# Rescheduling the start-up, statistics, normalisation and gate-transpose work of the fused RNN and MoE kernel across TensorE, VectorE and GpSimd

A Trainium2 kernel in raw Bass, reviewed for correctness before it was run.

## The reference

~~~python
import numpy as np
import jax
import jax.numpy as jnp
def _softmax(x, axis=-1):
    return jax.nn.softmax(x, axis=axis)
def _gelu(x):
    return jax.nn.gelu(x, approximate=True)
def _silu(x):
    return jax.nn.silu(x)
def _sigmoid(x):
    return jax.nn.sigmoid(x)
def _layernorm(x, axis=-1, eps=1e-05):
    m = jnp.mean(x, axis=axis, keepdims=True)
    v = jnp.var(x, axis=axis, keepdims=True)
    return (x - m) / jnp.sqrt(v + eps)
def _scatter_add(tgt, idx, src, axis=0):
    return tgt.at[idx].add(src)
def _segment_sum(src, seg, n):
    return jax.ops.segment_sum(src, seg, n)
kernel_name = 'mk_adaln_ffn_d1_seqx_r8_c1958a'
def setup_inputs(seed: int=0):
    np.random.seed(seed)
    _w = jnp.asarray
    def _rec_inputs():
        import jax
        import jax.numpy as jnp
        _rk = jax.random.key(seed)
        x = -0.000125 + 0.9999 * jax.random.normal(jax.random.fold_in(_rk, 1), (32, 32, 128), jnp.float32)
        _lenS = 32 - jax.random.randint(jax.random.fold_in(_rk, 7), (32,), 0, max(1, 32 // 4) + 1, jnp.int32)
        _lenS2 = 32 - jax.random.randint(jax.random.fold_in(_rk, 8), (32,), 0, max(1, 32 // 4) + 1, jnp.int32)
        cond_1024 = -0.00493535 + 1.00056 * jax.random.normal(jax.random.fold_in(_rk, 11), (32, 128), jnp.float32)
        return (x, cond_1024)
    x, cond_1024 = _rec_inputs()
    def _L0_cond_setup():
        import jax, jax.numpy as jnp
        import numpy as np
        N, T, D, H = (64, 64, 128, 128)
        key = jax.random.key(seed)
        k1, k2, k3, k4 = jax.random.split(key, 4)
        x = jax.random.normal(k1, (N, T, D), dtype=jnp.float32)
        h0 = jax.random.normal(k2, (N, H), dtype=jnp.float32)
        Wx = jax.random.normal(k3, (D, H), dtype=jnp.float32) / jnp.sqrt(jnp.float32(D))
        Wh = jax.random.normal(k4, (H, H), dtype=jnp.float32) / jnp.sqrt(jnp.float32(H))
        b = jnp.zeros((H,), dtype=jnp.float32)
        return {'x': x, 'h0': h0, 'Wx': Wx, 'Wh': Wh, 'b': b}
    _L0_cond_all = _L0_cond_setup()
    _L0_cond_in = {k: v for k, v in _L0_cond_all.items() if k in ('Wx', 'Wh', 'b')}
    del _L0_cond_all
    def _L0_ffn_setup():
        import jax, jax.numpy as jnp
        import numpy as np
        H = 128
        I = 128
        E = 16
        K = 4
        LIMIT = 7.0
        ALPHA = 1.702
        EPS = 1e-05
        key = jax.random.key(seed)
        ks = jax.random.split(key, 8)
        x = jax.random.normal(ks[0], (2, 64, H), dtype=jnp.float32)
        norm_scale = jnp.ones((H,), dtype=jnp.float32)
        wg = jax.random.normal(ks[1], (H, E), dtype=jnp.float32) * 0.02
        bg = jax.random.normal(ks[2], (E,), dtype=jnp.float32) * 0.02
        w1 = jax.random.normal(ks[3], (E, H, 2 * I), dtype=jnp.float32) * 0.02
        b1 = jax.random.normal(ks[4], (E, 2 * I), dtype=jnp.float32) * 0.02
        w2 = jax.random.normal(ks[5], (E, I, H), dtype=jnp.float32) * 0.02
        b2 = jax.random.normal(ks[6], (E, H), dtype=jnp.float32) * 0.02
        return {'x': x, 'norm_scale': norm_scale, 'wg': wg, 'bg': bg, 'w1': w1, 'b1': b1, 'w2': w2, 'b2': b2}
    _L0_ffn_all = _L0_ffn_setup()
    _L0_ffn_in = {k: v for k, v in _L0_ffn_all.items() if k in ('norm_scale', 'wg', 'bg', 'w1', 'b1', 'w2', 'b2')}
    del _L0_ffn_all
    return {'x': x, 'cond_1024': cond_1024, 'L0_cond_Wx': _L0_cond_in['Wx'], 'L0_cond_Wh': _L0_cond_in['Wh'], 'L0_cond_b': _L0_cond_in['b'], 'L0_ffn_norm_scale': _L0_ffn_in['norm_scale'], 'L0_ffn_wg': _L0_ffn_in['wg'], 'L0_ffn_bg': _L0_ffn_in['bg'], 'L0_ffn_w1': _L0_ffn_in['w1'], 'L0_ffn_b1': _L0_ffn_in['b1'], 'L0_ffn_w2': _L0_ffn_in['w2'], 'L0_ffn_b2': _L0_ffn_in['b2']}
def reference(x, cond_1024, L0_cond_Wx, L0_cond_Wh, L0_cond_b, L0_ffn_norm_scale, L0_ffn_wg, L0_ffn_bg, L0_ffn_w1, L0_ffn_b1, L0_ffn_w2, L0_ffn_b2):
    import jax
    import jax.numpy as jnp
    def _L0_cond_ref(x, h0, Wx, Wh, b):
        import jax, jax.numpy as jnp
        import numpy as np
        N, T, D, H = (64, 64, 128, 128)
        xw = jnp.einsum('ntd,dh->nth', x, Wx) + b
        def step(prev_h, xw_t):
            next_h = jnp.tanh(xw_t + prev_h @ Wh)
            return (next_h, next_h)
        _, hs = jax.lax.scan(step, h0, jnp.swapaxes(xw, 0, 1))
        return jnp.swapaxes(hs, 0, 1)
    def _L0_ffn_ref(x, norm_scale, wg, bg, w1, b1, w2, b2):
        import jax, jax.numpy as jnp
        import numpy as np
        H = 128
        I = 128
        E = 16
        K = 4
        LIMIT = 7.0
        ALPHA = 1.702
        EPS = 1e-05
        shape = x.shape
        xf = x.reshape(-1, shape[-1])
        xn = xf * jax.lax.rsqrt(jnp.mean(xf * xf, axis=-1, keepdims=True) + EPS) * norm_scale
        logits = xn @ wg + bg
        vals, idx = jax.lax.top_k(logits, K)
        gates = jax.nn.softmax(vals, axis=-1)
        gate_full = jnp.einsum('tke,tk->te', jax.nn.one_hot(idx, E, dtype=gates.dtype), gates)
        h = jnp.einsum('th,ehd->etd', xn, w1) + b1[:, None, :]
        a = jnp.minimum(h[..., ::2], LIMIT)
        b = jnp.clip(h[..., 1::2], -LIMIT, LIMIT)
        s = a * jax.nn.sigmoid(ALPHA * a) * (b + 1.0)
        y = jnp.einsum('eti,eih->eth', s, w2) + b2[:, None, :]
        t = jnp.einsum('eth,te->th', y, gate_full)
        return x + t.reshape(shape)
    x = x + _L0_ffn_ref(_L0_cond_ref(x, cond_1024, L0_cond_Wx, L0_cond_Wh, L0_cond_b), L0_ffn_norm_scale, L0_ffn_wg, L0_ffn_bg, L0_ffn_w1, L0_ffn_b1, L0_ffn_w2, L0_ffn_b2)
    return x
_drawn_inputs = setup_inputs
def setup_inputs(seed=0):
    import zlib
    import numpy as np
    out = dict(_drawn_inputs(seed))
    spreads = {'L0_cond_b': (0.0, 0.1), 'L0_ffn_norm_scale': (1.0, 0.6)}
    factors = {'L0_ffn_wg': 4.586,
     'L0_ffn_bg': 8.0,
     'L0_ffn_w1': 4.882,
     'L0_ffn_b1': 8.0,
     'L0_ffn_w2': 4.819,
     'L0_ffn_b2': 6.78}
    for name, (base, spread) in spreads.items():
        noise = np.random.default_rng([zlib.crc32(name.encode()), seed]).standard_normal(out[name].shape)
        drawn = base * np.exp(spread * noise) if base else spread * noise
        out[name] = jnp.asarray(drawn.astype(out[name].dtype))
    for name, factor in factors.items():
        out[name] = (out[name] * factor).astype(out[name].dtype)
    return out
~~~

## The kernel before

This version passed the check below.

Parts that the change does not touch are left out, as marked.

~~~python
import concourse.bass as bass
from concourse import mybir
from contextlib import ExitStack
def adaln_rnn_moe_kernel(nc, x, cond, wx, wh, b, norm_scale, wg, bg, w1, b1, w2, b2, out):
    F32 = mybir.dt.float32
    F32R = mybir.dt.float32r
    U32 = mybir.dt.uint32
    ALU = mybir.AluOpType
    ACT = mybir.ActivationFunctionType
    AX = mybir.AxisListType
    N, T, D = x.shape
    E, H, I2 = w1.shape
    P = 128
    W = 512
    K = 4
    LIMIT, EPS = 7.0, 1e-05
    TL = P // N
    NT = N * T // P
    NG = 4
    EG = E // NG
    NP = E // 2
    HI, LO, HI2 = 0, 32, 64
    CHUNKS = [2, 2, 4]
    NC = len(CHUNKS)
    TILE0 = [sum(CHUNKS[:c]) for c in range(NC + 1)]
    EXPERTS = [W // (n * P) for n in CHUNKS]
    UNIT0 = [sum(E // r for r in EXPERTS[:c]) for c in range(NC + 1)]
    NU = UNIT0[NC]
    WARM, WARM_START, WARM_STEP = 512, 9, 2
    LAG = 3
    SUM_DEPTH = 5
    GROUP0 = list(range(CHUNKS[0])) + list(range(CHUNKS[0], NT + 1, 2))
    XW_TILES = W // P
    NQ = NT // 2
    PW = 2 * P
    STEP_SLOTS = 2
    W1_AT = 2
    HEAD = TL * CHUNKS[0]
    STATS = [None] + [(TL * 2 * (q + 1) - 1 - HEAD) // STEP_SLOTS + 1 for q in range(1, NQ)]
    ROUTE, RSTD, GATES, GATES_T = [[None] + [v + k for v in STATS[1:]] for k in (1, 2, 3, 4)]
    ROWS_OUT = [UNIT0[c + 1] + LAG + 2 for c in range(NC - 1)] + [None]
    ctx = ExitStack()
    with ctx:
        def sb(name, shape, dt=F32):
            return ctx.enter_context(nc.sbuf_tensor(name, shape, dt))
        def pb(name):
            return ctx.enter_context(nc.psum_tensor(name, [P, W], F32))
        def sem(name):
            return ctx.enter_context(nc.semaphore(name))
        rows = sb("rows", [N + 2, D])
        wx_sb = sb("wx_sb", [D, H])
        wh_sb = sb("wh_sb", [H, H])
        x_sb = sb("x_sb", [N, T, D])
# ... lines 54 to 78 left out
        w2_lo = sb("w2_lo", [P, E, H], F32R)
        xT = sb("xT", [D, NT * P])
        hT = sb("hT", [H, (T + 1) * N])
        xh = sb("xh", [H, NT * P])
# ... lines 83 to 85 left out
        xn_lo = sb("xn_lo", [H, NT * P], F32R)
        meansq = sb("meansq", [P, NT])
        rstd = sb("rstd", [P, NT])
        raw = sb("raw", [P, NT, E])
        logits = sb("logits", [P, NT, E])
        top = sb("top", [P, NT, 8])
# ... lines 92 to 169 left out
        stored = sem("stored")
        dve_chain = sem("dve_chain")
        pool_chain = sem("pool_chain")
        block = ctx.enter_context(nc.Block())
# ... lines 174 to 176 left out
        def cols(c):
            return slice(TILE0[c] * P, TILE0[c + 1] * P)
        def hcols(c):
            return slice(N + TILE0[c] * P, N + TILE0[c + 1] * P)
        def tiles(c):
            return slice(TILE0[c], TILE0[c + 1])
        def group_tiles(g):
            return range(GROUP0[g], GROUP0[g + 1])
        def group_cols(g, at=0):
            return slice(at + GROUP0[g] * P, at + GROUP0[g + 1] * P)
        def last_group(c):
            return GROUP0.index(TILE0[c + 1]) - 1
        def pair_tiles(q):
            return range(2 * q, 2 * q + 2)
        def pair_group(q):
            return GROUP0.index(2 * q + 2) - 1
        def first_pair(c):
            return TILE0[c] // 2
        def unit(u):
            c = max(k for k in range(NC) if UNIT0[k] <= u)
            return c, (u - UNIT0[c]) * EXPERTS[c], EXPERTS[c]
        def part(c, k):
            return slice(k * CHUNKS[c] * P, (k + 1) * CHUNKS[c] * P)
        def width(u):
            c, e0, r = unit(u)
            return r * CHUNKS[c] * P
        def gate_bank(u):
            return psM if u == NU - 1 else psG
        def steps_at(u, slot):
            t = HEAD + STEP_SLOTS * u + slot
            return [t] if slot < STEP_SLOTS and t < T else []
        def step_psum(t):
            if t < TL:
                return psY[:, t * N:(t + 1) * N]
            k = t % (TL * XW_TILES)
            return psR[:, k * N:(k + 1) * N]
        def at(table, v):
            return [k for k, w in enumerate(table) if w is not None and w == v]
        def psM_turn(what):
            order = ["rows", "b1"] + [(k, g) for g in range(last_group(0) + 1) for k in ("stats", "rstd")]
            order.append(("gates", 0))
            later = []
            for q in range(1, NQ):
                g = pair_group(q)
                later += [(STATS[q], 1, ("stats", g)), (RSTD[q], 1, ("rstd", g)), (GATES_T[q], 3, ("gates", q))]
            later += [(ROWS_OUT[c], 4, ("out", c)) for c in range(NC - 1)]
            order += [k[2] for k in sorted(later, key=lambda k: k[:2])]
            return order.index(what) + 1
        @block.sync
        def _(sp):
            sp.dma_start(rows[0:N, :], cond).then_inc(rows_loaded, 16)
            sp.dma_start(x_sb[:, 0:TL, :], x[:, 0:TL, :]).then_inc(x0_loaded, 16)
            sp.dma_start(rows[N:N + 1, :], b.rearrange("(a n) -> a n", a=1)).then_inc(rows_loaded, 16)
            sp.dma_start(rows[N + 1:N + 2, :], norm_scale.rearrange("(a n) -> a n", a=1)).then_inc(rows_loaded, 16)
            sp.dma_start(x_sb[:, TL:T, :], x[:, TL:T, :]).then_inc(x_loaded, 16)
            sp.dma_start(wg_sb[:, :], wg).then_inc(wg_loaded, 16)
            for g in range(NG):
# ... lines 234 to 240 left out
            for r in (HI, LO, HI2):
                sp.dma_start(b2_sb[r:r + E, :], b2).then_inc(b2_loaded, 16)
            for c in range(NC):
                if c < NC - 1:
                    sp.wait_ge(m_read, psM_turn(("out", c)))
                else:
                    sp.wait_ge(rows_ready, 2)
                for s in range(TL):
                    sp.dma_start(out_v[s][:, tiles(c), :], y_sb[s * N:(s + 1) * N, tiles(c), :]).then_inc(stored, 16)
            sp.wait_ge(stored, 16 * TL * NC)
        @block.gpsimd
        def _(pool):
            chain = [0]
            def link(ins):
                chain[0] += 1
                ins.then_inc(pool_chain, 1)
                pool.wait_ge(pool_chain, chain[0])
            pool.dma_start(wx_sb[:, :], wx).then_inc(wx_loaded, 16)
            pool.dma_start(wh_sb[:, :], wh).then_inc(wh_loaded, 16)
# ... lines 260 to 271 left out
            def power_rstd(g):
                ts = group_tiles(g)
                pool.wait_ge(m_read, psM_turn(("stats", g)))
                nc.gpsimd.tensor_tensor(rstd[:, ts.start:ts.stop], meansq[:, ts.start:ts.stop],
                                        neg_half[:, :].to_broadcast([P, len(ts)]), ALU.pow).then_inc(rstd_ready, 1)
            def power_expo(q):
                tq = slice(2 * q, 2 * q + 2)
                pool.wait_ge(top_ready, q + 1)
                chain[0] += 1
                nc.gpsimd.tensor_tensor(expo[:, tq, 1:K], euler[:, :, :], diff[:, tq, 1:K],
                                        ALU.pow).then_inc(pool_chain, 1)
            def place_expo(q):
                pool.wait_ge(pool_chain, chain[0])
                pool.wait_ge(index_ready, q + 1)
                for j in pair_tiles(q):
                    last = nc.gpsimd.tensor_tensor(hot[:, j, :, :], hot[:, j, :, :],
                                                   expo[:, j:j + 1, :].to_broadcast([P, E, K]), ALU.mult)
                last.then_inc(hot_ready, 1)
            def xn_low(g):
                pool.wait_ge(xn_hi_ready, g - CHUNKS[0] + 1)
                nc.gpsimd.tensor_tensor(xn_lo[:, group_cols(g)], xn[:, group_cols(g)],
                                        xn_hi[:, group_cols(g)].bitcast(F32), ALU.subtract).then_inc(xn_ready, 1)
# ... lines 294 to 298 left out
            def add_residuals(q):
                qc = slice(q * PW, (q + 1) * PW)
                pool.wait_ge(step_done, 2 * TL * (q + 1))
                pool.wait_ge(xT_ready, 3)
                nc.gpsimd.tensor_tensor(xh[:, qc], xT[:, qc], hT[:, N + q * PW:N + (q + 1) * PW],
                                        ALU.add).then_inc(xh_ready, 1)
            power_rstd(0)
            power_rstd(1)
            w2_low(0)
            power_expo(0)
            place_expo(0)
            w2_low(1)
            w2_low(2)
            for v in range(NU + 1):
                for q in at(ROUTE, v - 1):
                    place_expo(q)
                if 1 <= v <= NU - 1:
                    u = v - 1
                    pool.wait_ge(hi_done, u + 1)
                    if u >= SUM_DEPTH:
                        pool.wait_ge(y_mm, u - SUM_DEPTH + 1)
                    w = width(u)
                    nc.gpsimd.tensor_tensor(act_lo[:, u % SUM_DEPTH, 0:w], actg[:, u % 3, 0:w],
                                            act_hi[:, u % SUM_DEPTH, 0:w].bitcast(F32),
                                            ALU.subtract).then_inc(lo_done, 1)
                for q in at(STATS, v):
                    power_rstd(pair_group(q))
                if v + 3 < NP:
                    w2_low(v + 3)
                for q in at(ROUTE, v):
                    power_expo(q)
                for q in at(RSTD, v):
                    xn_low(pair_group(q))
                for q in at(GATES, v):
                    if q == 1:
                        add_residuals(0)
                    add_residuals(q)
        @block.scalar
        def _(acte):
            acte.wait_ge(ident_ready, 1)
            nc.scalar.activation(act[:, 0, 0:1], zeros[:, 0:1], ACT.Gelu_apprx_sigmoid)
            def tanh(t):
                acte.wait_ge(step_mm, t + 1)
                nc.scalar.activation(hT[:, (t + 1) * N:(t + 2) * N], step_psum(t), ACT.Tanh,
                                     bias=b_col[:, 0:1]).then_inc(step_done, 1)
# ... lines 344 to 352 left out
            def square(g):
                acte.wait_ge(step_done, TL * GROUP0[g + 1])
                nc.scalar.activation(sq[:, group_cols(g)], hT[:, group_cols(g, N)], ACT.Square).then_inc(sq_ready, 1)
            def copy_gates(q):
                m = psM_turn(("gates", q))
                acte.wait_ge(m_mm, m)
                nc.scalar.activation(gT[:, q * PW:(q + 1) * PW], psM[:, 0:PW], ACT.Copy).then_inc(m_read, 1)
            def copy_rows(c):
                m = psM_turn(("out", c))
                acte.wait_ge(m_mm, m)
                nc.scalar.activation(y_sb[:, tiles(c), :].rearrange("p j d -> p (j d)"), psM[:, 0:CHUNKS[c] * P],
                                     ACT.Copy).then_inc(m_read, 1)
            def act_high(u):
                acte.wait_ge(actg_done, u + 1)
# ... lines 367 to 369 left out
                nc.scalar.activation(act_hi[:, u % SUM_DEPTH, 0:w], actg[:, u % 3, 0:w], ACT.Copy).then_inc(hi_done, 1)
            acte.wait_ge(m_read, psM_turn("rows"))
            for t in range(HEAD):
                tanh(t)
# ... lines 374 to 384 left out
            for u in range(NU):
                for q in at(GATES_T, u - 1):
                    copy_gates(q)
                for c in at(ROWS_OUT, u - 1):
                    copy_rows(c)
                c, e0, r = unit(u)
                if u == 0:
                    acte.wait_ge(m_read, psM_turn("b1"))
                acte.wait_ge(a_mm, u + 1)
                if u >= 2:
# ... lines 395 to 409 left out
                for t in steps_at(u, 1):
                    tanh(t)
                for q in at(STATS, u + 1):
                    square(pair_group(q))
                if u >= 1:
                    act_high(u - 1)
# ... lines 416 to 419 left out
            nc.scalar.activation(y_sb[:, NT - 4:NT - 2, :].rearrange("p j d -> p (j d)"), psA[0][:, 0:PW],
                                 ACT.Copy).then_inc(rows_ready, 1)
        @block.vector
        def _(dve):
            chain = [0]
            def link(ins):
                chain[0] += 1
                ins.then_inc(dve_chain, 1)
                dve.wait_ge(dve_chain, chain[0])
            def stats(g):
                ts = group_tiles(g)
                n = len(ts)
                early = g < CHUNKS[0]
                dve.wait_ge(m_mm, psM_turn(("stats", g)))
                nc.vector.tensor_scalar(meansq[:, ts.start:ts.stop], psM[:, 0:n], 1.0 / H, EPS, ALU.mult,
                                        ALU.add).then_inc(m_read if early else dve_chain, 1)
                if not early:
                    chain[0] += 1
                else:
                    dve.wait_ge(raw_mm, g + 1)
                bank = psB[0] if early else psM
                nc.vector.tensor_copy(raw[:, ts.start:ts.stop, :], bank[:, 16:16 + n * E]
                                      .rearrange("p (j e) -> p j e", e=E)).then_inc(raw_read if early else m_read, 1)
            def normalise(g):
                m = psM_turn(("rstd", g))
                dve.wait_ge(m_mm, m)
                nc.vector.scalar_tensor_tensor(xn[:, group_cols(g)], hT[:, group_cols(g, N)], b_col[:, 1:2],
                                               psM[:, 0:len(group_tiles(g)) * P], ALU.mult, ALU.mult).then_inc(m_read, 1)
                dve.wait_ge(m_read, m)
                hi = nc.vector.tensor_copy(xn_hi[:, group_cols(g)], xn[:, group_cols(g)])
                if g >= CHUNKS[0]:
                    hi.then_inc(xn_hi_ready, 1)
                    return
                link(hi)
                nc.vector.tensor_tensor(xn_lo[:, group_cols(g)], xn[:, group_cols(g)],
                                        xn_hi[:, group_cols(g)].bitcast(F32), ALU.subtract).then_inc(xn_ready, 1)
            def mark(ins):
                chain[0] += 1
                ins.then_inc(dve_chain, 1)
            def settled():
                dve.wait_ge(dve_chain, chain[0])
            def route_logits(q):
                dve.wait_ge(rstd_ready, pair_group(q) + 1)
                for j in pair_tiles(q):
                    last = nc.vector.scalar_tensor_tensor(logits[:, j, :], raw[:, j, :], rstd[:, j:j + 1], bg_sb[:, :],
                                                          ALU.mult, ALU.add)
                mark(last)
            def route_top(q):
                settled()
                for j in pair_tiles(q):
                    last = nc.vector.max(top[:, j, :], logits[:, j, :])
                mark(last)
            def route_index(q):
                settled()
                ts = slice(2 * q, 2 * q + 2)
                nc.vector.tensor_tensor(diff[:, ts, :], top[:, ts, 0:K], top[:, ts, 0:1].to_broadcast([P, 2, K]),
                                        ALU.subtract).then_inc(top_ready, 1)
                for j in pair_tiles(q):
                    last = nc.vector.max_index(top_i[:, j, :], top[:, j, :], logits[:, j, :])
                mark(last)
# ... lines 480 to 482 left out
            def route_hot(q):
                settled()
                for j in pair_tiles(q):
                    last = nc.vector.tensor_tensor(
                        hot[:, j, :, :], iota_e[:, :].rearrange("p (e o) -> p e o", o=1).to_broadcast([P, E, K]),
                        top_f[:, j:j + 1, :].to_broadcast([P, E, K]), ALU.is_equal)
                last.then_inc(index_ready, 1)
            def gates_sum(q):
                dve.wait_ge(hot_ready, q + 1)
                ts = slice(2 * q, 2 * q + 2)
                nc.vector.tensor_reduce(gate_sum[:, ts, :], hot[:, ts, :, :], AX.X, ALU.add)
                mark(nc.vector.tensor_reduce(den[:, ts], expo[:, ts, :], AX.X, ALU.add))
# ... lines 495 to 509 left out
            def gates_low(q):
                settled()
                ts = slice(2 * q, 2 * q + 2)
                nc.vector.tensor_tensor(gate_parts[:, ts, LO:LO + E], gates[:, ts, :],
                                        gate_parts[:, ts, HI:HI + E].bitcast(F32),
                                        ALU.subtract).then_inc(parts_ready, 1)
            def copy_gates(q):
                m = psM_turn(("gates", q))
                dve.wait_ge(m_mm, m)
                nc.vector.tensor_copy(gT[:, q * PW:(q + 1) * PW], psM[:, 0:PW]).then_inc(m_read, 1)
            def w1_low(p):
                pe_ = slice(2 * p, 2 * p + 2)
                for a in range(2):
# ... lines 523 to 526 left out
            def round_b2():
# ... lines 528 to 533 left out
                nc.vector.tensor_tensor(b2_rows[HI2:HI2 + E, :], b2_sb[HI2:HI2 + E, :],
                                        b2_hi[HI2:HI2 + E, :].bitcast(F32), ALU.subtract).then_inc(b2_rows_ready, 1)
            def add_h(c):
                dve.wait_ge(y_mm, UNIT0[c + 1])
                dve.wait_ge(xh_ready, first_pair(c + 1))
                nc.vector.tensor_tensor(yT[:, cols(c)], xh[:, cols(c)], psY[:, 0:CHUNKS[c] * P],
                                        ALU.add).then_inc(yT_ready, 1)
            nc.vector.memset(warm[:, :], 0.0).then_inc(warm_ready, 1)
            nc.vector.memset(b2_rows[:, :].bitcast(F32), 0.0)
            dve.wait_ge(m_mm, psM_turn("rows"))
            nc.vector.tensor_copy(hT[:, 0:N], psM[:, 0:N])
            nc.vector.tensor_copy(b_col[:, :], psM[:, N:N + 2]).then_inc(m_read, 1)
            dve.wait_ge(x_t, 1)
            nc.vector.tensor_copy(xT[:, 0:P], psB[0][:, 0:P]).then_inc(xT_ready, 1)
            dve.wait_ge(m_read, psM_turn("rows"))
            dve.wait_ge(wg_loaded, 16)
            nc.vector.tensor_scalar(wg_scaled[:, :], wg_sb[:, :], b_col[:, 1:2], None, ALU.mult).then_inc(wg_ready, 1)
            dve.wait_ge(x_t, 2)
            nc.vector.tensor_copy(xT[:, P:4 * P], psB[1][:, 0:3 * P]).then_inc(xT_ready, 1)
            dve.wait_ge(ident_ready, 1)
            link(nc.vector.tensor_tensor(pair_id[:, :], ident[:, HI:HI + E], ident[:, LO:LO + E], ALU.add))
            nc.vector.tensor_copy(select[:, :, :], pair_id[:, :].rearrange("p (e o) -> p e o", o=1)
                                  .to_broadcast([P, E, P])).then_inc(select_ready, 1)
            dve.wait_ge(m_mm, psM_turn("b1"))
            nc.vector.tensor_scalar(lim_b1a[:, :], psM[:, 0:E], -1.0, LIMIT, ALU.mult, ALU.add)
            nc.vector.tensor_scalar(one_b1b[:, :], psM[:, E:2 * E], 1.0, None, ALU.add).then_inc(m_read, 1)
            w1_low(0)
            stats(0)
            normalise(0)
            stats(1)
            w1_low(1)
            dve.wait_ge(x_t, 3)
            nc.vector.tensor_copy(xT[:, 4 * P:NT * P], psG[:, 0:(NT - 4) * P]).then_inc(xT_ready, 1)
            dve.wait_ge(consts_ready, 1)
            dve.wait_ge(bg_loaded, 16)
            normalise(1)
            route_logits(0)
            route_top(0)
            route_index(0)
            route_float(0)
            route_hot(0)
            round_b2()
            w1_low(2)
            gates_sum(0)
            gates_inverse(0)
            gates_scale(0)
            gates_high(0)
            gates_low(0)
            w1_low(3)
            copy_gates(0)
            for v in range(NU + 1):
                for c in range(NC - 1):
                    if v == UNIT0[c + 1] + LAG:
                        add_h(c)
                for q in at(GATES_T, v):
                    gates_low(q)
                if v < NU:
                    c, e0, r = unit(v)
                    dve.wait_ge(b_mm, v + 1)
                    for k in range(r):
                        o = part(c, k)
                        last = nc.vector.tensor_scalar(lin[:, v % 2, o], psB[v % 2][:, o],
                                                       one_b1b[:, e0 + k:e0 + k + 1], LIMIT + 1.0, ALU.add, ALU.min)
                    last.then_inc(lin_done, 1)
                for q in at(STATS, v):
                    stats(pair_group(q))
                for q in at(ROUTE, v):
                    route_logits(q)
                for q in at(ROUTE, v - 1):
                    route_float(q)
                for q in at(GATES, v):
                    gates_sum(q)
                if 1 <= v <= NU:
                    u = v - 1
                    dve.wait_ge(g_mm, u + 1)
                    dve.wait_ge(act_done, u + 1)
                    if u >= 3:
                        dve.wait_ge(lo_done, u - 2)
                    w = width(u)
                    nc.vector.tensor_tensor(actg[:, u % 3, 0:w], act[:, u % 2, 0:w],
                                            gate_bank(u)[:, 0:w],
                                            ALU.mult).then_inc(actg_done, 1)
                for q in at(ROUTE, v):
                    route_top(q)
                for q in at(ROUTE, v - 1):
                    route_hot(q)
                for q in at(GATES, v):
                    gates_inverse(q)
                if v < NU:
                    dve.wait_ge(lin_done, v + 1)
                    dve.wait_ge(swish_done, v + 1)
                    w = width(v)
                    nc.vector.scalar_tensor_tensor(act[:, v % 2, 0:w], lin[:, v % 2, 0:w], 1.0 - LIMIT,
                                                   swish[:, v % 3, 0:w], ALU.max, ALU.mult).then_inc(act_done, 1)
                for q in at(RSTD, v):
                    normalise(pair_group(q))
                if v + 4 < NP:
                    w1_low(v + 4)
                for q in at(ROUTE, v):
                    route_index(q)
                for q in at(GATES, v):
                    gates_scale(q)
                    gates_high(q)
                if v == NU:
                    u = v - 1
                    dve.wait_ge(hi_done, u + 1)
                    nc.vector.tensor_tensor(act_lo[:, u % SUM_DEPTH, :], actg[:, u % 3, :],
                                            act_hi[:, u % SUM_DEPTH, :].bitcast(F32),
                                            ALU.subtract).then_inc(last_lo_done, 1)
            dve.wait_ge(y_mm, NU)
            dve.wait_ge(xh_ready, NQ)
            for k in range(2):
                o = slice((NT - 4 + 2 * k) * P, (NT - 2 + 2 * k) * P)
                nc.vector.tensor_tensor(yT[:, o], xh[:, o], psY[:, k * PW:(k + 1) * PW], ALU.add).then_inc(yT_ready, 1)
            dve.wait_ge(out_mm, 2)
            nc.vector.tensor_copy(y_sb[:, NT - 2:NT, :], psA[1][:, 0:PW].rearrange("p (j d) -> p j d", d=D)
                                  ).then_inc(rows_ready, 1)
        @block.tensor
        def _(pe):
            def turn(what):
                if psM_turn(what) > 1:
                    pe.wait_ge(m_read, psM_turn(what) - 1)
            def transpose_x(j, bank, k):
                for s in range(TL):
                    o = k * P + s * N
                    last = nc.tensor.transpose(bank[:, o:o + N], x_sb[:, j * TL + s, :], ident[0:N, 0:N])
                return last
            def x_wx(j, n):
                pe.wait_ge(xT_ready, 1 if j == 0 else 2 if j < XW_TILES else 3)
                k = j % XW_TILES
                bank = psY if j == 0 else psR
                nc.tensor.matmul(bank[:, k * P:(k + n) * P], wx_sb[:, :], xT[:, j * P:(j + n) * P], start=True,
                                 stop=True, skip_group_check=True)
            def step(t):
                if t:
                    pe.wait_ge(step_done, t)
                if t == XW_TILES * TL:
                    x_wx(XW_TILES, NT - XW_TILES)
                nc.tensor.matmul(step_psum(t), wh_sb[:, :], hT[:, t * N:(t + 1) * N], start=False, stop=True,
                                 skip_group_check=True).then_inc(step_mm, 1)
            def stats(g):
                ts = group_tiles(g)
                early = g < CHUNKS[0]
                pe.wait_ge(sq_ready, g + 1)
                turn(("stats", g))
                for k, j in enumerate(ts):
                    last = nc.tensor.matmul(psM[:, k:k + 1], sq[:, j * P:(j + 1) * P], ones[:, :], start=True, stop=True)
                if early:
                    last.then_inc(m_mm, 1)
                    if g:
                        pe.wait_ge(raw_read, g)
                bank = psB[0] if early else psM
                for k, j in enumerate(ts):
                    last = nc.tensor.matmul(bank[:, 16 + k * E:16 + (k + 1) * E], hT[:, N + j * P:N + (j + 1) * P],
                                            wg_scaled[:, :], start=True, stop=True)
                last.then_inc(raw_mm if early else m_mm, 1)
            def lay_rstd(g):
                pe.wait_ge(rstd_ready, g + 1)
                turn(("rstd", g))
                for k, j in enumerate(group_tiles(g)):
                    last = nc.tensor.transpose(psM[:, k * P:(k + 1) * P], rstd[:, j:j + 1].to_broadcast([P, P]),
                                               ident[:, :])
                last.then_inc(m_mm, 1)
            def keep_warm(n):
                for _ in range(n):
                    nc.tensor.matmul(psA[1][:, 0:WARM], warm[:, 0:P], warm[:, 0:WARM], start=True, stop=True)
            def transpose_gates(q):
                pe.wait_ge(parts_ready, q + 1)
                turn(("gates", q))
                for k, j in enumerate(pair_tiles(q)):
                    last = nc.tensor.transpose(psM[:, k * P:(k + 1) * P], gate_parts[:, j, :].bitcast(F32),
                                               ident[:, :])
                last.then_inc(m_mm, 1)
            def up(u, a, bank, done):
                c, e0, r = unit(u)
                for k in range(r):
                    o = bank[:, part(c, k)]
                    for m, (w, x_part) in enumerate(((w1_hi, xn_hi), (w1_lo, xn_hi), (w1_hi, xn_lo))):
                        last = nc.tensor.matmul(o, w[:, e0 + k, a, :], x_part[:, cols(c)], start=(m == 0), stop=(m == 2))
                last.then_inc(done, 1)
            def lay_gates(u):
                c, e0, r = unit(u)
                n = CHUNKS[c] * P
                if u == UNIT0[c]:
                    pe.wait_ge(m_read, psM_turn(("gates", first_pair(c + 1) - 1)))
                if u == NU - 1:
                    pe.wait_ge(m_read, psM_turn(("out", NC - 2)))
                elif u >= 1:
                    pe.wait_ge(actg_done, u)
# ... lines 723 to 726 left out
            def down(u):
                c, e0, r = unit(u)
                n = CHUNKS[c] * P
                if u == UNIT0[c]:
                    if c:
                        pe.wait_ge(yT_ready, c)
                    nc.tensor.matmul(psY[:, 0:n], b2_rows[:, :], gT[:, cols(c)], start=True, stop=False)
                if u < NU - 1:
                    pe.wait_ge(lo_done, u + 1)
                else:
                    pe.wait_ge(last_lo_done, 1)
                if c == 0:
                    pe.wait_ge(w2_ready, (e0 + r - 1) // 2 + 1)
                for k in range(r):
                    for m, (w, act_part) in enumerate(((w2_hi, act_hi), (w2_lo, act_hi), (w2_hi, act_lo))):
                        last = nc.tensor.matmul(psY[:, 0:n], w[:, e0 + k, :], act_part[:, u % SUM_DEPTH, part(c, k)],
                                                start=False, stop=(e0 + k == E - 1 and m == 2))
                last.then_inc(y_mm, 1)
            def transpose_out(c):
                pe.wait_ge(yT_ready, c + 1)
                turn(("out", c))
                for k in range(CHUNKS[c]):
                    j = TILE0[c] + k
                    last = nc.tensor.transpose(psM[:, k * P:(k + 1) * P], yT[:, j * P:(j + 1) * P], ident[:, :])
                last.then_inc(m_mm, 1)
            pe.wait_ge(warm_ready, 1)
            keep_warm(WARM_START)
            pe.wait_ge(ident_ready, 1)
            pe.wait_ge(rows_loaded, 48)
            nc.tensor.transpose(psM[:, 0:N + 2], rows[:, :], ident[0:N + 2, 0:N + 2]).then_inc(m_mm, 1)
            pe.wait_ge(x0_loaded, 16)
            transpose_x(0, psB[0], 0).then_inc(x_t, 1)
            pe.wait_ge(wx_loaded, 16)
            pe.wait_ge(wh_loaded, 16)
            pe.wait_ge(m_read, psM_turn("rows"))
            x_wx(0, 1)
            for t in range(HEAD):
                step(t)
                if t == 0:
                    pe.wait_ge(x_loaded, 16)
                if t < 3:
                    last = transpose_x(t + 1, psB[1], t)
                if t == 2:
                    last.then_inc(x_t, 1)
                if t == 3:
                    x_wx(1, XW_TILES - 1)
                if t == 4:
                    pe.wait_ge(b1_loaded, 16)
                    turn("b1")
                    for a in range(2):
                        last = nc.tensor.transpose(psM[:, a * E:(a + 1) * E], b1_sb[:, a::2], ident[0:E, 0:E])
                    last.then_inc(m_mm, 1)
                if t == TL + 1:
                    pe.wait_ge(consts_ready, 1)
                    pe.wait_ge(wg_ready, 1)
                    stats(0)
                if t == HEAD - 1:
                    lay_rstd(0)
            stats(1)
            for j in range(4, NT):
                last = transpose_x(j, psG, j - 4)
            last.then_inc(x_t, 1)
            lay_rstd(1)
            keep_warm(WARM_STEP)
            for v in range(NU + LAG):
                if v < NU:
                    c, e0, r = unit(v)
                    if c == 0:
                        pe.wait_ge(w1_ready, (e0 + r - 1) // 2 + 1)
                    if v == UNIT0[c]:
                        pe.wait_ge(xn_ready, last_group(c) + 1)
                    if v >= 2:
                        pe.wait_ge(relu_done, v - 1)
                    up(v, 0, psA[v % 2], a_mm)
                    for t in steps_at(v, 0):
                        step(t)
                    for q in at(STATS, v):
                        stats(pair_group(q))
                    if v >= 2:
                        pe.wait_ge(lin_done, v - 1)
                    up(v, 1, psB[v % 2], b_mm)
                    for q in at(RSTD, v):
                        lay_rstd(pair_group(q))
                if v == 0:
                    transpose_gates(0)
                    pe.wait_ge(b2_rows_ready, 1)
                    pe.wait_ge(select_ready, 1)
                if 1 <= v <= NU:
                    lay_gates(v - 1)
                for t in steps_at(v, 1):
                    step(t)
                if v >= LAG:
                    down(v - LAG)
                for q in at(GATES_T, v):
                    transpose_gates(q)
                for c in at(ROWS_OUT, v):
                    transpose_out(c)
            for k in range(2):
                pe.wait_ge(yT_ready, NC + k)
                for i in range(2):
                    j = NT - 4 + 2 * k + i
                    last = nc.tensor.transpose(psA[k][:, i * P:(i + 1) * P], yT[:, j * P:(j + 1) * P], ident[:, :])
                last.then_inc(out_mm, 1)
_INS = ["x", "cond_1024", "L0_cond_Wx", "L0_cond_Wh", "L0_cond_b", "L0_ffn_norm_scale", "L0_ffn_wg", "L0_ffn_bg",
        "L0_ffn_w1", "L0_ffn_b1", "L0_ffn_w2", "L0_ffn_b2"]
def kernel(**inputs):
# ... lines 833 to 838 left out
    for name in _INS:
        a = _np.ascontiguousarray(inputs[name])
        arrays[f"in_{name}"] = a
        args.append(nc.dram_tensor(f"in_{name}", a.shape, _mybir.dt.from_np(a.dtype), kind="ExternalInput").ap())
    out = nc.dram_tensor("out", inputs["x"].shape, _mybir.dt.float32, kind="ExternalOutput").ap()
    adaln_rnn_moe_kernel(nc, *args, out)
    r = _run(nc, [arrays], core_ids=[0])
    return r.results[0]["out"]
~~~

## The change

The change shortens the start-up and brings normalisation of the later tile pairs forward. Sums of squares are split from the router logits. The first pair's logits are computed once after the head steps, and the input projection and `x` transposes are split around the work that the first expert unit needs. `lay_rstd` moves one unit earlier, to the end of the unit, and VectorE normalises at the top of the next. The first gate transpose moves to unit 1, and finished rows leave one unit later so that the turns on `psM` do not stall.

~~~diff
--- before.py
+++ after.py
@@ -29,17 +29,18 @@
     WARM, WARM_START, WARM_STEP = 512, 9, 2
     LAG = 3
     SUM_DEPTH = 5
     GROUP0 = list(range(CHUNKS[0])) + list(range(CHUNKS[0], NT + 1, 2))
+    X_SPLIT = 5
     XW_TILES = W // P
     NQ = NT // 2
     PW = 2 * P
     STEP_SLOTS = 2
     W1_AT = 2
     HEAD = TL * CHUNKS[0]
     STATS = [None] + [(TL * 2 * (q + 1) - 1 - HEAD) // STEP_SLOTS + 1 for q in range(1, NQ)]
-    ROUTE, RSTD, GATES, GATES_T = [[None] + [v + k for v in STATS[1:]] for k in (1, 2, 3, 4)]
-    ROWS_OUT = [UNIT0[c + 1] + LAG + 2 for c in range(NC - 1)] + [None]
+    RSTD, GATES, GATES_T = [[None] + [v + k for v in STATS[1:]] for k in (1, 3, 4)]
+    ROWS_OUT = [UNIT0[c + 1] + LAG + 3 for c in range(NC - 1)] + [None]
     ctx = ExitStack()
     with ctx:
         def sb(name, shape, dt=F32):
             return ctx.enter_context(nc.sbuf_tensor(name, shape, dt))
@@ -217,9 +218,9 @@
             order.append(("gates", 0))
             later = []
             for q in range(1, NQ):
                 g = pair_group(q)
-                later += [(STATS[q], 1, ("stats", g)), (RSTD[q], 1, ("rstd", g)), (GATES_T[q], 3, ("gates", q))]
+                later += [(STATS[q], 1, ("stats", g)), (RSTD[q], 2, ("rstd", g)), (GATES_T[q], 3, ("gates", q))]
             later += [(ROWS_OUT[c], 4, ("out", c)) for c in range(NC - 1)]
             order += [k[2] for k in sorted(later, key=lambda k: k[:2])]
             return order.index(what) + 1
         @block.sync
@@ -309,9 +310,10 @@
             place_expo(0)
             w2_low(1)
             w2_low(2)
             for v in range(NU + 1):
-                for q in at(ROUTE, v - 1):
+                for q in at(RSTD, v - 1):
+                    xn_low(pair_group(q))
                     place_expo(q)
                 if 1 <= v <= NU - 1:
                     u = v - 1
                     pool.wait_ge(hi_done, u + 1)
@@ -324,12 +326,10 @@
                 for q in at(STATS, v):
                     power_rstd(pair_group(q))
                 if v + 3 < NP:
                     w2_low(v + 3)
-                for q in at(ROUTE, v):
+                for q in at(RSTD, v):
                     power_expo(q)
-                for q in at(RSTD, v):
-                    xn_low(pair_group(q))
                 for q in at(GATES, v):
                     if q == 1:
                         add_residuals(0)
                     add_residuals(q)
@@ -428,19 +428,18 @@
                 dve.wait_ge(dve_chain, chain[0])
             def stats(g):
                 ts = group_tiles(g)
                 n = len(ts)
-                early = g < CHUNKS[0]
                 dve.wait_ge(m_mm, psM_turn(("stats", g)))
-                nc.vector.tensor_scalar(meansq[:, ts.start:ts.stop], psM[:, 0:n], 1.0 / H, EPS, ALU.mult,
-                                        ALU.add).then_inc(m_read if early else dve_chain, 1)
-                if not early:
-                    chain[0] += 1
+                mean = nc.vector.tensor_scalar(meansq[:, ts.start:ts.stop], psM[:, 0:n], 1.0 / H, EPS, ALU.mult,
+                                               ALU.add)
+                if g < CHUNKS[0]:
+                    mean.then_inc(m_read, 1)
                 else:
-                    dve.wait_ge(raw_mm, g + 1)
-                bank = psB[0] if early else psM
-                nc.vector.tensor_copy(raw[:, ts.start:ts.stop, :], bank[:, 16:16 + n * E]
-                                      .rearrange("p (j e) -> p j e", e=E)).then_inc(raw_read if early else m_read, 1)
+                    copy_raw(ts, psM).then_inc(m_read, 1)
+            def copy_raw(ts, bank):
+                return nc.vector.tensor_copy(raw[:, ts.start:ts.stop, :], bank[:, 16:16 + len(ts) * E]
+                                             .rearrange("p (j e) -> p j e", e=E))
             def normalise(g):
                 m = psM_turn(("rstd", g))
                 dve.wait_ge(m_mm, m)
                 nc.vector.scalar_tensor_tensor(xn[:, group_cols(g)], hT[:, group_cols(g, N)], b_col[:, 1:2],
@@ -560,32 +559,36 @@
             w1_low(0)
             stats(0)
             normalise(0)
             stats(1)
-            w1_low(1)
-            dve.wait_ge(x_t, 3)
-            nc.vector.tensor_copy(xT[:, 4 * P:NT * P], psG[:, 0:(NT - 4) * P]).then_inc(xT_ready, 1)
+            dve.wait_ge(raw_mm, 1)
+            copy_raw(pair_tiles(0), psB[0]).then_inc(raw_read, 1)
             dve.wait_ge(consts_ready, 1)
             dve.wait_ge(bg_loaded, 16)
             normalise(1)
             route_logits(0)
             route_top(0)
             route_index(0)
             route_float(0)
             route_hot(0)
+            dve.wait_ge(x_t, 3)
+            nc.vector.tensor_copy(xT[:, 4 * P:NT * P], psG[:, 0:(NT - 4) * P]).then_inc(xT_ready, 1)
+            w1_low(1)
             round_b2()
-            w1_low(2)
             gates_sum(0)
             gates_inverse(0)
             gates_scale(0)
             gates_high(0)
             gates_low(0)
+            w1_low(2)
+            copy_gates(0)
             w1_low(3)
-            copy_gates(0)
             for v in range(NU + 1):
                 for c in range(NC - 1):
                     if v == UNIT0[c + 1] + LAG:
                         add_h(c)
+                for q in at(RSTD, v - 1):
+                    normalise(pair_group(q))
                 for q in at(GATES_T, v):
                     gates_low(q)
                 if v < NU:
                     c, e0, r = unit(v)
@@ -596,11 +599,11 @@
                                                        one_b1b[:, e0 + k:e0 + k + 1], LIMIT + 1.0, ALU.add, ALU.min)
                     last.then_inc(lin_done, 1)
                 for q in at(STATS, v):
                     stats(pair_group(q))
-                for q in at(ROUTE, v):
+                for q in at(RSTD, v):
                     route_logits(q)
-                for q in at(ROUTE, v - 1):
+                for q in at(RSTD, v - 1):
                     route_float(q)
                 for q in at(GATES, v):
                     gates_sum(q)
                 if 1 <= v <= NU:
@@ -612,11 +615,11 @@
                     w = width(u)
                     nc.vector.tensor_tensor(actg[:, u % 3, 0:w], act[:, u % 2, 0:w],
                                             gate_bank(u)[:, 0:w],
                                             ALU.mult).then_inc(actg_done, 1)
-                for q in at(ROUTE, v):
+                for q in at(RSTD, v):
                     route_top(q)
-                for q in at(ROUTE, v - 1):
+                for q in at(RSTD, v - 1):
                     route_hot(q)
                 for q in at(GATES, v):
                     gates_inverse(q)
                 if v < NU:
@@ -624,13 +627,11 @@
                     dve.wait_ge(swish_done, v + 1)
                     w = width(v)
                     nc.vector.scalar_tensor_tensor(act[:, v % 2, 0:w], lin[:, v % 2, 0:w], 1.0 - LIMIT,
                                                    swish[:, v % 3, 0:w], ALU.max, ALU.mult).then_inc(act_done, 1)
-                for q in at(RSTD, v):
-                    normalise(pair_group(q))
                 if v + 4 < NP:
                     w1_low(v + 4)
-                for q in at(ROUTE, v):
+                for q in at(RSTD, v):
                     route_index(q)
                 for q in at(GATES, v):
                     gates_scale(q)
                     gates_high(q)
@@ -670,24 +671,19 @@
                 if t == XW_TILES * TL:
                     x_wx(XW_TILES, NT - XW_TILES)
                 nc.tensor.matmul(step_psum(t), wh_sb[:, :], hT[:, t * N:(t + 1) * N], start=False, stop=True,
                                  skip_group_check=True).then_inc(step_mm, 1)
-            def stats(g):
-                ts = group_tiles(g)
-                early = g < CHUNKS[0]
+            def sums(g):
                 pe.wait_ge(sq_ready, g + 1)
                 turn(("stats", g))
-                for k, j in enumerate(ts):
+                for k, j in enumerate(group_tiles(g)):
                     last = nc.tensor.matmul(psM[:, k:k + 1], sq[:, j * P:(j + 1) * P], ones[:, :], start=True, stop=True)
-                if early:
-                    last.then_inc(m_mm, 1)
-                    if g:
-                        pe.wait_ge(raw_read, g)
-                bank = psB[0] if early else psM
+                return last
+            def raw_logits(ts, bank):
                 for k, j in enumerate(ts):
                     last = nc.tensor.matmul(bank[:, 16 + k * E:16 + (k + 1) * E], hT[:, N + j * P:N + (j + 1) * P],
                                             wg_scaled[:, :], start=True, stop=True)
-                last.then_inc(raw_mm if early else m_mm, 1)
+                return last
             def lay_rstd(g):
                 pe.wait_ge(rstd_ready, g + 1)
                 turn(("rstd", g))
                 for k, j in enumerate(group_tiles(g)):
@@ -768,27 +764,29 @@
                     last = transpose_x(t + 1, psB[1], t)
                 if t == 2:
                     last.then_inc(x_t, 1)
                 if t == 3:
-                    x_wx(1, XW_TILES - 1)
+                    x_wx(1, 1)
                 if t == 4:
                     pe.wait_ge(b1_loaded, 16)
                     turn("b1")
                     for a in range(2):
                         last = nc.tensor.transpose(psM[:, a * E:(a + 1) * E], b1_sb[:, a::2], ident[0:E, 0:E])
                     last.then_inc(m_mm, 1)
                 if t == TL + 1:
                     pe.wait_ge(consts_ready, 1)
-                    pe.wait_ge(wg_ready, 1)
-                    stats(0)
+                    sums(0).then_inc(m_mm, 1)
                 if t == HEAD - 1:
                     lay_rstd(0)
-            stats(1)
+            sums(1).then_inc(m_mm, 1)
+            pe.wait_ge(wg_ready, 1)
+            raw_logits(pair_tiles(0), psB[0]).then_inc(raw_mm, 1)
+            x_wx(2, XW_TILES - 2)
             for j in range(4, NT):
+                if j == X_SPLIT:
+                    lay_rstd(1)
                 last = transpose_x(j, psG, j - 4)
             last.then_inc(x_t, 1)
-            lay_rstd(1)
-            keep_warm(WARM_STEP)
             for v in range(NU + LAG):
                 if v < NU:
                     c, e0, r = unit(v)
                     if c == 0:
@@ -799,25 +797,28 @@
                         pe.wait_ge(relu_done, v - 1)
                     up(v, 0, psA[v % 2], a_mm)
                     for t in steps_at(v, 0):
                         step(t)
+                    if v == 1:
+                        transpose_gates(0)
+                        pe.wait_ge(b2_rows_ready, 1)
+                        pe.wait_ge(select_ready, 1)
                     for q in at(STATS, v):
-                        stats(pair_group(q))
+                        sums(pair_group(q))
+                        raw_logits(pair_tiles(q), psM).then_inc(m_mm, 1)
                     if v >= 2:
                         pe.wait_ge(lin_done, v - 1)
+                    if v == 0:
+                        pe.wait_ge(raw_read, 1)
                     up(v, 1, psB[v % 2], b_mm)
-                    for q in at(RSTD, v):
-                        lay_rstd(pair_group(q))
-                if v == 0:
-                    transpose_gates(0)
-                    pe.wait_ge(b2_rows_ready, 1)
-                    pe.wait_ge(select_ready, 1)
                 if 1 <= v <= NU:
                     lay_gates(v - 1)
                 for t in steps_at(v, 1):
                     step(t)
                 if v >= LAG:
                     down(v - LAG)
+                for q in at(RSTD, v):
+                    lay_rstd(pair_group(q))
                 for q in at(GATES_T, v):
                     transpose_gates(q)
                 for c in at(ROWS_OUT, v):
                     transpose_out(c)
~~~

## The check

The check is the build for the chip, then a run in the instruction-level simulator with its race detector on. The run must end, and the outputs must be finite and agree with the reference within bounds. The ways it can end:

A. it passes
B. a data race: two accesses to the same memory (SBUF, PSUM or DRAM) that nothing orders, a PSUM bank conflict among them
C. a semaphore race: a wait that different increments can meet, or an increment or clear that is not ordered with a wait and can change what the wait sees
D. deadlock or hang: instructions wait on each other for ever, whether the build finds the cycle, the simulator stops, or the run times out
E. NaN or inf turns up in an output or on the way
F. wrong values: finite, but they differ from the reference by more than the check allows
G. a read of memory that was never written or still holds another tile's data, or an access out of bounds
H. the build refuses the kernel: no space, an operand or instruction that the hardware rules do not allow, or a check of the builder such as low-precision accumulation
I. the chip stops the program with an error

## The review, before the run

Constants: TL=4, NT=8, UNIT0=[0,8,16,32], NU=32, GROUP0=[0,1,2,4,6,8], HEAD=8. STATS=4,8,12; RSTD=5,9,13; GATES=7,11,15; GATES_T=8,12,16; ROWS_OUT=14,22.

**psM turns (highest risk).** `psM_turn` now gives rows 1, b1 2, stats0 3, rstd0 4, stats1 5, rstd1 6, gates0 7, stats2 8, rstd2 9, stats3 10, gates1 11, rstd3 12, stats4 13, gates2 14, rstd4 15, out0 16, gates3 17, out1 18.
- TensorE's program order matches. Gates0 is at v=1, stats2 at v=4, and `lay_rstd(2)` at the end of v=5. At v=8 stats3 is mid-unit and gates1 at the end, and so on to out1 at v=22.
- Every turn after the first starts with a call to `turn`. The last `lay_gates`, which writes `psM`, waits for out1 (18).
- `m_read` has several incrementing engines, but each increment needs its own `m_mm` turn, so no wait can be met by the wrong one.
- For g≥2, `sums` has no increment and `raw_logits(..., psM).then_inc(m_mm, 1)` has the only one. VectorE's single `m_read` increment sits on `copy_raw`, after the mean in program order, so GpSimd's read of `meansq` is covered.
- Dropping the `dve_chain` increment also drops `chain[0] += 1`, so the counts agree.

**psR.** `x_wx(1, 1)` fills columns 128:256 for steps 4–7, and `x_wx(2, 2)` later fills 256:512.
- The second has `start=True` and clears the bank's written bits. Steps 4–7 have finished accumulating by then, and steps 8–15 add only to columns it has just written.
- Tanh 7 reads the same bank, which could collide. `sums(1)` first waits `sq_ready` 2, and `square(1)` follows `step_done` 8, so tanh 7 is complete.

**psB[0].** The transposed tile 0 is read before `xT_ready` 1. The logits go to 16:48 under `raw_mm` 1. `pe.wait_ge(raw_read, 1)` precedes `up(0, 1, psB[0])`. Each semaphore now gets one increment and one matching wait. `wg_ready` and `sq_ready` 2 cover the operands.

**raw inside VectorE.** Between `copy_raw` and `route_logits(0)`, `normalise(1)` waits on its own `m_read` 6 and on `link(hi)`, as before.

**psG.** The `xT` copy from psG moved later but still precedes `copy_gates(0)`. `lay_gates(0)` waits `m_read` 7, so it cannot overwrite psG early. `xT_ready` 3 is first needed by TensorE at step 16, in unit 4.

**Start-up cycle.** VectorE's `copy_gates(0)` now needs TensorE to pass `up(0,*)`, `up(1,0)` and step 10.
- These need `w1_ready` 2, `xn_ready` 2, `raw_read` 1 and tanh 9. `w1_low(1)` and `normalise(1)` come earlier on VectorE, and tanh 9 is in ScalarE's unit 0.
- `parts_ready`, `b2_rows_ready` and `select_ready` also come before `copy_gates(0)`.
- `w1_low(3)`, moved behind it, is first needed at v=3. No cycle.

**Steady state.** For q=1, VectorE's `normalise(2)` at v=6 waits for `m_mm` 9 from TensorE's v=5.
- That needs `rstd_ready` 3 from GpSimd's v=4, and behind it `hi_done` 4 and VectorE's v=4 product. All are earlier.
- GpSimd's v=6 waits for `xn_hi_ready` and then `index_ready`, both from VectorE's v=6. VectorE's product there needs only `lo_done` 3 from GpSimd, so nothing circles back.
- q=2 and q=3 repeat this at v=10 and v=14.
- `xn_low` reaches `xn_ready` 3 and 5 well before v=8 and v=16.

**Rows out.** `transpose_out(0)` at v=14 needs `m_read` 15 from `normalise(4)` at the top of VectorE's v=14, which waits only for TensorE's v=13. ScalarE copies at u=15, before the gates3 turn. The output DMA uses the same turn number.

**Shapes, numerics, names.** `pair_tiles(q)` equals `group_tiles(q+1)` for q≥1, and pair 0 spans groups 0 and 1. Arithmetic is unchanged. No visible line still names `ROUTE`.

Least trusted place: the second projection into `psR`. Its order against tanh 7 comes only through `sq_ready`, and that holds.

A 90%, B 3%, C 1%, D 3%, E 0.5%, F 1%, G 0.5%, H 0.5%, I 0.5%.

Forecast: A

## The result

The version passed the check.

## Which parts matter

Each of these was run through the same check:

- the change without its part at lines 564 to 583 (from `w1_low(1)`) of the kernel before: read memory that it had not written, or went out of bounds ("RuntimeError: Attempt to read data for sbuf tensor raw (id: 45) accessed memory that's uninitialized")

## Why

**The first pair's raw logits.** This is the one place that a run decides. `stats(g)` on VectorE no longer copies logits for the early groups; it only does `mean.then_inc(m_read, 1)`. The sole writer of the first pair in `raw` is now `copy_raw(pair_tiles(0), psB[0]).then_inc(raw_read, 1)`. The later `copy_raw(ts, psM)` calls cover tiles 2 and up.

Without the part at lines 564 to 583, that writer is gone. The run stopped on an uninitialised read of `raw`, and by reading the code the reader is `route_logits(0)`. TensorE would also have had no increment to meet `pe.wait_ge(raw_read, 1)` at v=0, but the run did not get as far as reporting that. The part left out also held several reorderings, and the message points only at `raw`.

The copy itself is ordered. `dve.wait_ge(raw_mm, 1)` follows TensorE's write. `normalise(1)` then waits for its own later increments before `route_logits(0)` reads. `psB[0]` is safe for `up(0, 1, psB[0])` twice over: through `raw_read`, and through `xn_ready` 2, which `normalise(1)` raises after the copy. Whether the explicit wait is needed was not run.

**The split projection into `psR`.** `x_wx(1, 1)` fills columns 128:256 for steps 4 to 7, and `x_wx(2, XW_TILES - 2)` fills 256:512 after the head. The second starts a new group in the same bank. The Trainium skill's PSUM page says that this clears the written bits of the bank, not its data.
- Steps 4 to 7 have already accumulated by then. Between those steps, the clear would have made a later step overwrite its projection (not run).
- Tanh 7 reads the same bank. `sums(1)` stands before the projection and waits for `sq_ready` 2. `square(1)` waits for `step_done` 8. Placed before `sums(1)`, the projection could have met that read (not run).

**The first gates.** On TensorE's trip v=1, `transpose_gates(0)` stands before `lay_gates(0)`, which waits for `m_read` 7. In the opposite order TensorE would wait for a copy of data that it had not yet produced (not run).

On VectorE, `copy_gates(0)` stands before the unit loop and waits for that transpose. TensorE reaches the transpose only after `w1_ready` 2, so `w1_low(1)` has to stay ahead of `copy_gates(0)`, and it does. `w1_low(3)` may follow, because unit 3 is the first to need it.

**Turns on `psM`.** The order table and TensorE's program agree: gates0 is 7, stats2 8, rstd2 9, stats3 10, gates1 11, rstd3 12, stats4 13, gates2 14, rstd4 15, out0 16, gates3 17, out1 18. In the stats turn of each group from 2 up there is one `m_mm` increment, on `raw_logits`, and one `m_read` increment, on `copy_raw`. A second increment on either side would have shifted every later turn (not run).

Because `m_read` follows the mean in VectorE order, `power_rstd` reads a finished `meansq`. Its `rstd_ready` in turn orders `raw` before `route_logits`. Dropping the `dve_chain` increment together with `chain[0] += 1` keeps that count true.

**Normalisation brought forward.** VectorE's `normalise(2)` at v=6 waits for `lay_rstd(2)` at the end of TensorE's v=5. That needs `rstd_ready` 3 from GpSimd's v=4. GpSimd's v=6 waits on VectorE's v=6, whose own need from GpSimd there is `lo_done` 3, raised at v=3. Nothing circles.

Apart from the `raw` copy, these points rest on reading and on the pass. Lines left out, such as the body of `w1_low`, could not be read.

## On a chip

No chip run is shown. By the Trainium skill's PSUM page, two engines that touch one bank and 32-partition quadrant at the same time raise an error and can return wrong data on trn2, so the waits around `psR`, `psB[0]` and `psM` carry the same weight there. What dropping `keep_warm(WARM_STEP)` costs in clock rate is a timing matter that this check does not measure.

## The review in hindsight

The forecast was right. What decided it was the numbered `psM` turn table checked against TensorE's program order, together with the start-up trace that listed what TensorE needs before `copy_gates(0)`. The `psR` point was also closed by the right line: tanh 7 is ordered only through `sq_ready`.

There is one real gap. Under "raw inside VectorE" the review checks the order between `copy_raw` and `route_logits(0)`, but it never says that the early `stats` calls stopped writing `raw`, nor that the new copy is the only writer of the first pair. The run with that part left out shows that this was a load-bearing link. The line on `psB[0]` is sound, though it does not notice that `xn_ready` 2 already orders the same reuse.

## What to carry to other kernels

When a helper is split and one of its writes moves to the call site, list every range that the old helper wrote and find its new writer; here, leaving out the part that holds the call-site copy gave an uninitialised read. When a `start=True` matmul is moved or split within a PSUM bank, check that no group in that bank is still accumulating, since the start clears the bank's written bits, and that no other engine is still reading the bank.
